# A change to a kernel

A Trainium2 kernel in raw Bass. Each change is traced through the code before it is run; then its result is given, and at the end why.

## The inputs

The reference program's inputs, by name, type and shape:

~~~text
x: float32 [8, 256, 256]
ctx_1024: float32 [8, 256, 256]
mask_BxS2_ff1: float32 [8, 256]
g_xattn: float32 [2]
g_ffn: float32 [2]
L0_ffn_Wg: float32 [256, 16]
L0_ffn_bg: float32 [16]
L0_ffn_W1: float32 [16, 256, 1024]
L0_ffn_b1: float32 [16, 1024]
L0_ffn_W2: float32 [16, 1024, 256]
L0_ffn_b2: float32 [16, 256]
L1_xattn_wq: float32 [256, 256]
L1_xattn_wk: float32 [256, 256]
L1_xattn_wv: float32 [256, 256]
L1_xattn_ln_gamma: float32 [256]
L1_xattn_ln_beta: float32 [256]
L1_xattn_dense_w: float32 [256, 256]
L1_xattn_dense_b: float32 [256]
L1_ffn_rn_g: float32 [256]
L1_ffn_rn_b: float32 [256]
L1_ffn_router_w: float32 [8, 256]
L1_ffn_router_b: float32 [8]
L1_ffn_ln_g: float32 [8, 256]
L1_ffn_ln_b: float32 [8, 256]
L1_ffn_w1: float32 [8, 256, 1024]
L1_ffn_b1: float32 [8, 1024]
L1_ffn_w2: float32 [8, 1024, 256]
L1_ffn_b2: float32 [8, 256]
~~~

## The kernel

This version passes the check below. Parts that the changes do not touch are left out, as marked.

~~~python
from contextlib import ExitStack
import numpy as np
import concourse.bass as bass
from concourse import mybir
F32, BF16, I32, U32 = mybir.dt.float32, mybir.dt.bfloat16, mybir.dt.int32, mybir.dt.uint32
ACT = mybir.ActivationFunctionType
ALU = mybir.AluOpType
AX = mybir.AxisListType
P = 128
B, S, D = 8, 256, 256
NT = B * S // P
H, DH = 16, 16
HU = 8
NU = 2 * B
# ... lines 15 to 19 left out
class Unit:
    def __init__(self, c, reg=None):
        self.c, self.reg = c, reg
    def __add__(self, d):
        return Unit(self.c + d, self.reg)
    def __sub__(self, d):
        return Unit(self.c - d, self.reg)
    def times(self, a, b=0):
        return a * self.c + b if self.reg is None else self.reg * (4 * a) + (a * self.c + b)
    def over4(self, a, b=0):
        return a * (self.c // 4) + b if self.reg is None else self.reg * a + (a * (self.c // 4) + b)
    def tile(self):
        return 2 * (self.c // 2) if self.reg is None else self.reg * 4 + 2 * (self.c // 2)
    def turn(self, m, a):
        k = a * (self.c // m + 1)
        return k if self.reg is None else self.reg * (a * (4 // m)) + k
    def mod(self, m):
        return self.c % m
    def valid(self):
        return self.reg is not None or 0 <= self.c < NU
    def prepared(self):
        return self.reg is not None or 0 <= self.c <= NU
# ... lines 42 to 50 left out
def over_units(e, step, first=-2, last=NU + 2):
    for n in range(first, LOOP_FROM):
# ... lines 53 to 56 left out
    for n in range(LOOP_FROM + 4 * LOOPS, last + 1):
        step(Unit(n))
def attention(nc, top, a, K):
    x_sb, ctx_sb, gates, identf = K["x"], K["ctx"], K["gates"], K["identf"]
    x, ctx_in, g_x, g_f = a["x"], a["ctx_1024"], a["g_xattn"], a["g_ffn"]
    with ExitStack() as ctx:
        sb = lambda n, s, d: ctx.enter_context(nc.sbuf_tensor("a_" + n, s, d))
        ps = lambda n, s, d: ctx.enter_context(nc.psum_tensor(n, s, d))
        sem = top
        stats, mv, vare, mhalf, rstd, nmr = K["ln"]
# ... lines 67 to 102 left out
        s_xw, s_zr, s_nm = sem("s_xw"), sem("s_zr"), sem("s_nm")
# ... lines 104 to 106 left out
        def _(e):
# ... lines 108 to 110 left out
            load(x_sb, x, 0, s_x)
# ... lines 112 to 114 left out
            for i in range(1, NX):
                load(x_sb, x, i, s_x)
            for i in range(1, NX):
                load(ctx_sb, ctx_in, i, s_cx)
            def step(n):
# ... lines 120 to 125 left out
                if u.prepared():
                    r = u.mod(2)
                    wait(e, s_p3, u.times(2, 2))
                    if u.reg is not None or u.c >= 2:
# ... lines 130 to 134 left out
                if u.prepared():
                    wait(e, s_s2, (u - 4).times(4, 4))
                    cnt = 48 * (u.c // 2 + 1) if u.reg is None else u.reg * 96 + 48 * (u.c // 2 + 1)
# ... lines 138 to 144 left out
            over_units(e, step, -2, NU)
            e.wait_ge(s_q6[NU % 4], 96 * (NU // 4 + 1))
# ... lines 147 to 149 left out
        def _(e):
# ... lines 151 to 156 left out
            e.memset(x_sb[:, NT:, :], 0.0).then_inc(s_cst, 1)
# ... lines 158 to 189 left out
            def step(n):
                if n.reg is None and n.c == 1:
                    for i in range(1, NX):
                        e.wait_ge(s_cx[i], 16)
                first = n.reg is None and n.c < 0
                if first:
# ... lines 196 to 210 left out
                if u.prepared():
                    r = u.mod(2)
                    pr = parts[:, r]
                    wait(e, s_r1, u.times(1, 1))
                    e.tensor_copy(pr[:, 2:4, :].rearrange("p s t -> p (s t)"), res[:]).then_inc(s_p2, 1)
                    wait(e, s_p2, u.times(1, 1))
                    e.tensor_tensor(pr[:, 4, :], res[:, 0:S], pr[:, 2, :], ALU.subtract).then_inc(s_p3, 1)
                    e.tensor_tensor(pr[:, 1, :], res[:, S:2 * S], pr[:, 3, :], ALU.subtract).then_inc(s_p3, 1)
                if (n + 2).prepared() and not first:
                    copy_ctx(n + 3)
                if n.valid():
                    r = n.mod(4)
                    wait(e, s_pv, (n - 4).times(2, 3))
                    e.tensor_copy(v32[:, r, :, :, 0:DH].rearrange("p c h d -> p c h d"),
                                  ctx_sb[:, bass.ds(n.tile(), 2), P * n.mod(2):P * n.mod(2) + P].rearrange(
                                      "p c (h d) -> p c h d", d=DH)).then_inc(s_v, 1)
# ... lines 227 to 232 stand in the diff
            e.memset(K["onesf"][:], 1.0).then_inc(s_zr, 1)
            e.wait_ge(s_zr, 4)
            e.affine_select(out=K["tri"][:], in_=K["tri"][:], compare_op=ALU.is_gt, fill=0.0, base=0,
                            pattern=[[1, P]], channel_multiplier=-1).then_inc(s_zr, 1)
            e.wait_ge(s_zr, 5)
        @block.scalar
        def _(e):
            def normalise(n):
                wait(e, s_tt, (n - 2).times(1, 1))
                for c in range(2):
                    t = n.tile() + c
                    e.activation(qn[:, n.mod(2), c:c + 1, :], x_sb[:, bass.ds(t, 1), P * n.mod(2):P * n.mod(2) + P],
                                 ACT.Identity, bias=nmr[:, bass.ds(t, 1)], scale=rstd[:, bass.ds(t, 1)]).then_inc(s_qn, 1)
            def evac(m, g):
                k = m.times(2, g + 1)
                wait(e, s_pv, k)
# ... lines 249 to 255 left out
            def step(n):
                m, u = n - 2, n + 2
                first = n.reg is None and n.c < 0
                if first:
# ... lines 260 to 264 left out
                if u.prepared():
                    wait(e, s_tt, u.times(1, 1))
                    if u.reg is not None or u.c >= 2:
                        v = u - 2
                        cnt = 48 * (v.c // 2 + 1) if v.reg is None else v.reg * 96 + 48 * (v.c // 2 + 1)
# ... lines 270 to 272 left out
                if (n - 1).valid():
                    w = n - 1
                    wait(e, s_mt, w.times(1, 1))
                    if w.reg is not None or w.c >= 2:
# ... lines 277 to 285 left out
                if n.reg is None and n.c == 1:
                    e.wait_ge(s_nm, 4)
                if u.prepared() and not first:
# ... lines 289 to 297 left out
        def _(e):
# ... lines 299 to 302 left out
            def statistics(g):
                sl = slice(4 * g, 4 * g + 4)
                e.wait_ge(s_x[g], 16)
                for t in range(4 * g, 4 * g + 4):
                    e.bn_stats(stats[:, t, :], x_sb[:, t, :]).then_inc(s_dv, 1)
# ... lines 308 to 314 left out
            def norm(m, g):
# ... lines 316 to 318 left out
                e.reciprocal(rz[:], tr[:, :, :, DH]).then_inc(s_xw, 1)
                wait(e, s_xw, m.times(4, 2 * g + 1))
# ... lines 321 to 327 left out
                xs = x_sb[:, bass.ds(m.tile(), 2), c0:c0 + 4 * DH]
                e.tensor_tensor(xs, xs, on[:], ALU.add).then_inc(s_xw, 1)
# ... lines 330 to 338 left out
            def step(n):
# ... lines 340 to 342 left out
                if n.valid():
                    heads(n, 0, 3)
                if u.prepared():
                    wait(e, s_p1, u.times(1, 1))
                    wait(e, s_p3, (u - 1).times(2, 2))
                    e.tensor_tensor(res[:].rearrange("p (s t) -> p s t", s=2), M[:].rearrange("p (s t) -> p s t", s=2),
                                    parts[:, u.mod(2), 0:6:5, :], ALU.subtract).then_inc(s_r1, 1)
                if n.valid():
                    heads(n, 3, 4)
                if (m - 1).valid():
                    norm(m - 1, 1)
                if n.valid():
                    heads(n, 4, 8)
                if n.reg is None and n.c <= 0:
                    statistics(n.c + 3)
                if n.reg is None and n.c <= 1:
# ... lines 359 to 365 stand in the diff
            def split_transposes(u):
                wait(e, s_qn, u.times(2, 2))
                wait(e, s_cu, u.times(1, 1))
                wait(e, s_mte, (u - 4).times(1, 1))
                wait(e, s_r1, u.times(1, 0))
                for s, src in ((0, qn), (1, cu)):
                    for c in range(2):
                        i = e.transpose(M[:, S * s + P * c:S * s + P * c + P], src[:, u.mod(2), c, :], identf[:])
                i.then_inc(s_tt, 1)
            def max_transposes(m):
                wait(e, s_mp, m.times(4, 4))
                wait(e, s_r1, (m + 3).times(1, 1) if (m + 3).prepared() else NU + 1)
                for c in range(2):
                    i = e.transpose(MT[:, c, :], mp[:, m.mod(2), c].rearrange("p f h -> p (f h)"), ident[:])
                i.then_inc(s_mt, 1)
            def pass1(n, h):
# ... lines 382 to 392 left out
            def pass2(m, u):
                r = m.mod(4)
                if u == 0:
                    wait(e, s_m[r], m.over4(16, 16))
                    if m.reg is None and m.c == 0:
# ... lines 398 to 445 left out
    def __init__(self, e, sem, count=0):
        self.e, self.sem, self.count = e, sem, count
# ... lines 448 to 453 left out
E0, CAP = 16, P
E1 = 8
TOK = B * S
PAIRS = 2 * TOK // P
SLOTS = PAIRS + E1 - 1
SKIP = 1 << 16
def clear_rows(e, table, K):
    for i in range(table.shape[0] // 1024):
        e.dma_start(table[i * 1024:(i + 1) * 1024, :].rearrange("(p c) d -> p (c d)", p=P), K["zeros"][:]
                    ).then_inc(K["s_zero"], 16)
        K["n_zero"] += 16
GT = 4
def layer_norm_rows(sem, name, x_sb, out_sb, tmp, twice=False, eps=1e-5, before=None):
    stats, mv, vare, mhalf, rstd, nmr = tmp
    s_st, s_var, s_rs, s_nm, s_out = (sem(name + n) for n in ("_stats", "_var", "_rstd", "_nmr", "_out"))
    groups, powers = NT // GT, 2 if twice else 1
# ... lines 470 to 477 stand in the diff
                for t in tiles:
                    ready = before(e, t)
                e.wait_ge(*ready)
            for t in tiles:
                e.bn_stats(stats[:, t, :], x_sb[:, t, :]).then_inc(s_st, 1)
            done[0] += GT
            e.wait_ge(s_st, done[0])
            for t in tiles:
                e.bn_aggr(mv[:, t, :], stats[:, t, :]).then_inc(s_st, 1)
            done[0] += GT
            e.wait_ge(s_st, done[0])
            e.tensor_scalar(vare[:, cols(g)], mv[:, cols(g), 1], eps, None, ALU.add).then_inc(s_var, 1)
        def again(g):
            e.wait_ge(s_rs, order.index((g, 0)) + 1)
            for other in (rstd[:, cols(g)], rstd[:, cols(g)]):
                e.tensor_tensor(mv[:, cols(g), 1], mv[:, cols(g), 1], other, ALU.mult).then_inc(s_st, 1)
                done[0] += 1
                e.wait_ge(s_st, done[0])
            e.tensor_scalar(vare[:, cols(g)], mv[:, cols(g), 1], eps, None, ALU.add).then_inc(s_var, 1)
        def shift(g):
            e.wait_ge(s_rs, order.index((g, powers - 1)) + 1)
            if twice:
                e.tensor_tensor(rstd[:, cols(g)], rstd[:, cols(g)], stats[:, cols(g), 0], ALU.mult).then_inc(s_st, 1)
# ... lines 501 to 515 stand in the diff
    def act(e, t):
        e.wait_ge(s_nm, t // GT + 1)
        e.activation(out_sb[:, t, :], x_sb[:, t, :], ACT.Identity, bias=nmr[:, t:t + 1], scale=rstd[:, t:t + 1]
                     ).then_inc(s_out, 1)
    def act_ahead(e, t):
        ahead = 6
        for u in range(ahead if t == 0 else 0):
            act(e, u)
        if t + ahead < NT:
            act(e, t + ahead)
    return dve, pool, act_ahead, s_out
def first_max(c, e, lg, ne, mx, w, wm, oh, iw):
    sh = [P, NT, ne]
    c(e.tensor_reduce(mx, lg, axis=AX.X, op=ALU.max))
    c(e.tensor_tensor(w, lg, mx.unsqueeze(2).to_broadcast(sh), ALU.is_equal))
    c(e.tensor_tensor(w, w, iw, ALU.mult))
    c(e.tensor_reduce(wm, w, axis=AX.X, op=ALU.max))
# ... lines 533 to 541 left out
def expert_tiles(nc, sem, pre, K, tiles, rows_dram, y_dram, table, func, cols, affine, load, load_small, then=None):
    w1, w2, s_w1, s_w2, ready = K["w1"], K["w2"], K["s_w1"], K["s_w2"], K["w_ready"]
    WR = len(s_w1)
    with ExitStack() as ctx:
        sb = lambda n, s, d: ctx.enter_context(nc.sbuf_tensor(pre + n, s, d))
        ps = lambda n, s, d: ctx.enter_context(nc.psum_tensor(pre + n, s, d))
        rows = sb("rows", [P, 4, D], F32)
# ... lines 549 to 563 left out
        def has(n):
            return n.reg is not None or 0 <= n.c < tiles
        def each(e, step, first, last):
            for n in range(first, 3):
# ... lines 568 to 571 left out
            for n in range(3 + 4 * loops, last + 1):
                step(Unit(n))
        with nc.Block() as block:
            @block.sync
            def _(e):
# ... lines 577 to 582 left out
                def weights(n, second):
                    if has(n) and (n.reg is not None or n.c >= ready):
                        if second:
# ... lines 586 to 596 left out
                if then is not None:
# ... lines 598 to 601 left out
            def _(e):
                def turn_rows(n):
                    wait(e, s_rw[n.mod(4)], n.over4(16, 16))
                    wait(e, s_te, (n - 2).times(1, 1))
                    for k in range(2):
                        i = e.transpose(T[n.mod(2)][:, P * k:P * k + P], rows[:, n.mod(4), P * k:P * k + P], K["identf"][:])
# ... lines 608 to 639 left out
            def _(e):
# ... lines 641 to 651 left out
                if then is not None:
                    then.store(e)
            @block.vector
            def _(e):
# ... lines 656 to 688 left out
                if then is not None:
                    then.add(e)
            @block.gpsimd
            def _(e):
                def fetch(n):
# ... lines 694 to 696 left out
                    e.indirect_dma_start(rows[:, r], None, rows_dram, bass.IndirectOffsetOnAxis(ap=idx[:, r, 0:1], axis=0),
# ... lines 698 to 712 left out
class AddRows:
    def __init__(self, ctx, nc, sem, y_dram, weights, x_sb, out):
        self.y_dram, self.weights, self.x_sb, self.out = y_dram, weights, x_sb, out
# ... lines 716 to 725 left out
    def add(self, e):
        n = len(self.weights)
        for t in range(NT):
            if t % 2 == 0:
                e.wait_ge(self.s_g[t // 2], 16 * n)
            for k in range(n):
                if k:
                    e.wait_ge(self.s_c, t * n + k)
                e.scalar_tensor_tensor(self.x_sb[:, t, :], self.yg[:, k, t, :], self.weights[k][:, t:t + 1],
                                       self.x_sb[:, t, :], ALU.mult, ALU.add).then_inc(self.s_c, 1)
    def store(self, e):
        for t in range(0, NT, 2):
            e.wait_ge(self.s_c, (t + 2) * len(self.weights))
            e.dma_start(self.out.rearrange("b (c p) d -> p (b c) d", p=P)[:, t:t + 2, :], self.x_sb[:, t:t + 2, :]
# ... lines 740 to 744 left out
def store_rows(e, rows_dram, src, s_ln, s):
    for g in range(NT // GT):
        e.wait_ge(s_ln, GT * g + GT)
        e.dma_start(rows_dram.rearrange("(t p) d -> p t d", p=P)[:, GT * g:GT * g + GT, :], src[:, GT * g:GT * g + GT, :]
# ... lines 749 to 752 left out
def list_scaled(e, rhs, part, token_tile, s):
    if part is not None:
# ... lines 755 to 758 left out
def list_products(e, lists, oh_pos, rhs, first, last):
    for t in range(NT):
        i = e.matmul(lists, oh_pos[:, t, :], rhs[:, t].rearrange("p a n -> p (a n)"), start=(first and t == 0),
                     stop=(last and t == NT - 1))
    return i
def list_table(c, e, table, lists, n, f, ii):
    used, part, tile = (lists[:, n * i:n * i + n] for i in range(3))
    c(e.tensor_copy(f[:, 0, :], part))
    c(e.scalar_tensor_tensor(f[:, 0, :], tile, float(P), f[:, 0, :], ALU.mult, ALU.add))
    c(e.scalar_tensor_tensor(f[:, 1, :], used, -float(SKIP), f[:, 0, :], ALU.mult, ALU.add))
    c(e.tensor_scalar(table[:, :, 1], f[:, 1, :], float(SKIP), None, ALU.add))
    c(e.tensor_copy(ii, f[:, 0, :]))
    c(e.tensor_scalar(table[:, :, 0], ii, TOK - 1, None, ALU.bitwise_and))
def switch_layer(nc, sem, a, K):
    x_sb, gates = K["x"], K["gates"]
    with ExitStack() as ctx:
        sb = lambda n, s, d: ctx.enter_context(nc.sbuf_tensor("b_" + n, s, d))
        gk = K["gk0"]
        table = sb("table", [P, E0, 2], I32)
        b1T = sb("b1T", [P, E0 * NJ], F32)
        s_par, s_b1, s_rt, s_sc, s_sd = (sem("b_" + n) for n in ("par", "b1", "rt", "sc", "scaled"))
# ... lines 780 to 786 stand in the diff
            xT = sb2("xT", [P, 4, 2, 2, P], F32)
            lg, w, iw, ex = (sb2(n, [P, NT, E0], F32) for n in ("lg", "w", "iw", "ex"))
            oh = sb2("oh", [P, NT, E0], BF16)
            place = sb2("place", [P, P], F32)
            part, ttile = sb2("part", [P, NT], F32), sb2("ttile", [P, NT], F32)
            ohp = sb2("ohp", [P, NT, P], BF16)
            rhs = sb2("rhs", [P, NT, 3, E0], BF16)
            lf = sb2("lf", [P, 2, E0], F32)
            li = sb2("li", [P, E0], I32)
            t1 = sb2("t1", [P, 8, NT], F32)
            T = [ps2(f"T{i}", [P, 2, 2, P], F32) for i in range(4)]
            L = ps2("L", [P, 512], F32)
# ... lines 799 to 805 stand in the diff
            with nc.Block() as block:
                @block.sync
                def _(e):
                    e.dma_start(wg[:], a["L0_ffn_Wg"].rearrange("(k p) e -> p k e", p=P)).then_inc(s_par, 16)
                    e.dma_start(bg[:], a["L0_ffn_bg"].rearrange("(o n) -> o n", o=1).to_broadcast([P, E0])).then_inc(s_par, 16)
                    e.dma_start(b1r[:], a["L0_ffn_b1"].rearrange("e (j i) -> (e j) i", i=P)).then_inc(s_par, 16)
                    store_rows(e, K["rows"], xn, s_ln, s_sc)
                    for n in range(K["w_ready"]):
                        load_w0(e, a, Unit(n), 0, K["w1"][:, n], K["s_w1"][n])
                        load_w0(e, a, Unit(n), 1, K["w2"][:, n], K["s_w2"][n])
                    e.wait_ge(s_sc, 16 * (NT // GT))
                    e.wait_ge(K["s_zero"], K["n_zero"])
                @block.gpsimd
                def _(e):
# ... lines 820 to 826 stand in the diff
                def _(e):
                    def logits(u):
                        e.wait_ge(s_te, u + 1)
                        for t in range(2):
                            for k in range(2):
                                i = e.matmul(Lv[:, 2 * u + t, :], xT[:, u % 4, t, k, :], wg[:, k, :], start=(k == 0), stop=(k == 1))
                        i.then_inc(s_l, 1)
                    e.wait_ge(s_par, 48)
                    for u in range(NT // 2):
                        e.wait_ge(s_ln, 2 * u + 2)
                        wait(e, s_te, u - 3)
                        for t in range(2):
                            for k in range(2):
                                i = e.transpose(T[u % 4][:, t, k, :], xn[:, 2 * u + t, P * k:P * k + P], K["identf"][:])
                        i.then_inc(s_t, 1)
                        if u >= 2:
# ... lines 843 to 845 left out
                    e.transpose(T[0][:, 0, 0, :], b1r[:], K["identf"][:]).then_inc(s_b1, 1)
                    e.wait_ge(s_r2, AT_OH)
                    prefix_counts(e, Cv, oh, E0, K["tri"], K["onesb"]).then_inc(s_cn, 1)
                    e.wait_ge(s_rt, 2)
                    e.wait_ge(s_sd, 2)
                    list_products(e, L[:, 256:256 + 3 * E0], ohp, rhs, True, True).then_inc(s_cn, 1)
                @block.scalar
                def _(e):
                    for t in range(NT):
                        ln_act(e, t)
                    e.wait_ge(s_b1, 1)
                    e.activation(b1T[:], T[0][:, 0, 0, :], ACT.Copy).then_inc(s_b1, 1)
                    e.wait_ge(s_r2, AT_EX)
                    e.activation(ex[:], ex[:], ACT.Exp).then_inc(s_ex, 1)
                    e.wait_ge(s_io, 4)
                    e.wait_ge(s_rt, 1)
# ... lines 862 to 868 stand in the diff
                        e.tensor_copy(xT[:, u % 4], T[u % 4][:]).then_inc(s_te, 1)
                    e.wait_ge(s_l, NT // 2)
                    e.wait_ge(s_io, N_IO)
                    e.wait_ge(s_par, N_PAR)
                    c = Chain(e, s_r2)
                    mx, wm, pos, keep, sl, g, se = (t1[:, i, :] for i in range(7))
                    c(e.tensor_tensor(lg[:], Lv, bg[:].unsqueeze(1).to_broadcast([P, NT, E0]), ALU.add))
                    first_max(c, e, lg[:], E0, mx, w[:], wm, oh[:], iw[:])
                    assert c.count == AT_OH
                    c(e.tensor_tensor(ex[:], lg[:], mx.unsqueeze(2).to_broadcast([P, NT, E0]), ALU.subtract))
                    assert c.count == AT_EX
                    e.wait_ge(s_cn, 1)
                    c(e.tensor_tensor(w[:], Cv, oh[:], ALU.mult))
                    c(e.tensor_reduce(pos, w[:], axis=AX.X, op=ALU.add))
                    c(e.tensor_scalar(keep, pos, float(CAP), None, ALU.is_lt))
                    r = Chain(e, s_rt)
# ... lines 885 to 892 left out
        def load(e, n, second, dst, s, free):
            free()
            load_w0(e, a, n, second, dst, s)
# ... lines 896 to 898 left out
        expert_tiles(nc, sem, "e0_", K, E0, K["rows"], K["y0"], table, ACT.Relu, NJ, False, load, load_small)
def load_w0(e, a, n, second, dst, s):
    if second:
# ... lines 902 to 905 left out
def linear_attention(nc, sem, a, K):
    x_sb, ctx_sb, gates = K["x"], K["ctx"], K["gates"]
# ... lines 908 to 910 left out
    with ExitStack() as ctx:
        sb = lambda n, s, d=F32: ctx.enter_context(nc.sbuf_tensor("c_" + n, s, d))
# ... lines 913 to 919 left out
        xn = sb("xn", [P, NT, D])
        xT = sb("xT", [P, 2, 2, 2, P])
        qkv = sb("qkv", [P, NT, W3 + 2])
        tmp = sb("tmp", [P, 2, W3])
# ... lines 924 to 937 left out
        mv2 = sb("mv2", [P, 2, 2])
# ... lines 939 to 947 left out
        s_y0, s_add = [sem(f"c_y0{i}") for i in range(NT // GT)], sem("c_add")
        def add_expert(e, t):
            e.wait_ge(s_y0[t // GT], 16)
            e.scalar_tensor_tensor(x_sb[:, t, :], y0[:, t, :], K["gk0"][:, t:t + 1], x_sb[:, t, :], ALU.mult, ALU.add
                                   ).then_inc(s_add, 1)
            return s_add, t + 1
        ln_dve, ln_pool, ln_act, s_ln = layer_norm_rows(sem, "c_ln", x_sb, xn, K["ln"], before=add_expert)
        (s_t, s_tx, s_p, s_sq, s_bn, s_ap, s_af, s_dv) = (sem("c_" + n) for n in ("t", "tx", "p", "sq", "bn", "ap", "af", "dv"))
        s_fin, s_qv, s_gw, s_rl, s_mk = (sem("c_" + n) for n in ("fin", "qv", "gw", "rl", "mk"))
        s_kv, s_bd, s_qt, s_qe, s_at, s_an, s_ot, s_oe, s_dd, s_db, s_d2, s_s2 = (
# ... lines 958 to 1025 left out
        def attend_scalar(e, last_tiles):
            for t in range(NT + LAG + 2):
# ... lines 1028 to 1039 left out
                if 0 <= u < NT:
                    e.wait_ge(s_d2, 4 * u + 2)
                    e.activation(rs2[:, u % 2], mv2[:, u % 2, 1:2], ACT.Sqrt, bias=epsc[:]).then_inc(s_s2, 1)
        def attend_vector(e, last_tile):
# ... lines 1044 to 1059 left out
                    i = e.tensor_tensor(att[:, t % 4, P * h:P * h + P].rearrange("p (h d) -> p h d", d=DH),
                                        AT[r][:, h, 0:P].rearrange("p (h d) -> p h d", d=DH),
                                        zr[:, r, h, :].unsqueeze(2).to_broadcast([P, HU, DH]), ALU.mult)
                i.then_inc(s_an, 1)
            def dense_stats(t):
                e.wait_ge(s_dd, t + 1)
                e.bn_stats(st2[:, t % 2, :], DN[t % 2][:, 0:D]).then_inc(s_d2, 1)
                e.wait_ge(s_d2, 4 * t + 1)
                e.bn_aggr(mv2[:, t % 2, :], st2[:, t % 2, :]).then_inc(s_d2, 1)
            def dense_norm(t):
                r = t % 2
                e.wait_ge(s_d2, 4 * t + 2)
                e.scalar_tensor_tensor(dn[:, r], DN[r][:, 0:D], mv2[:, r, 0:1], gamg[:], ALU.subtract, ALU.mult).then_inc(s_db, 1)
                e.wait_ge(s_s2, t + 1)
                e.reciprocal(rs2[:, r], rs2[:, r]).then_inc(s_d2, 1)
                e.wait_ge(s_d2, 4 * t + 3)
# ... lines 1076 to 1081 stand in the diff
            for t in range(NT + LAG + 2):
                if t % 2 == 0 and t // 2 + 1 < B:
                    block_diag(t // 2 + 1)
                if 0 <= t - 1 < NT:
                    divide(t - 1)
                if 0 <= t - LAG - 2 < NT:
                    dense_stats(t - LAG - 2)
                    dense_norm(t - LAG - 2)
        with nc.Block() as block:
            @block.sync
            def _(e):
                for g in range(NT // GT):
                    e.dma_start(y0[:, GT * g:GT * g + GT, :], K["y0"].rearrange("(t p) d -> p t d", p=P)[:, GT * g:GT * g + GT, :]
                                ).then_inc(s_y0[g], 16)
                for i, n in enumerate(("wq", "wk", "wv")):
                    e.dma_start(wqkv[:, :, D * i:D * i + D], a["L1_xattn_" + n].rearrange("(k p) n -> p k n", p=P)).then_inc(s_w, 16)
# ... lines 1098 to 1105 left out
            def _(e):
# ... lines 1107 to 1110 left out
                                  pattern=[[-DH, HU]], channel_multiplier=1))
                c(e.affine_select(out=headm[:], in_=headm[:], compare_op=ALU.is_ge, fill=0.0, base=DH - 1,
                                  pattern=[[DH, HU]], channel_multiplier=-1))
                c(e.tensor_copy(mask[:, 0:P].rearrange("p (h d) -> p h d", d=DH), headm[:].unsqueeze(2).to_broadcast([P, HU, DH])))
                c(e.tensor_copy(mask[:, P:HW], headm[:]))
                c(e.memset(qkv[:, :, 2 * D + P:2 * D + P + 1], 1.0))
                c(e.memset(qkv[:, :, W3 + 1:W3 + 2], 1.0))
                ln_pool(e)
                e.wait_ge(s_w, 16 * 8)
                e.wait_ge(s_gw, 2)
                for t in range(NT):
                    r = t % 2
                    q = tmp[:, r, 0:D]
                    e.wait_ge(s_ap, t + 1)
                    c2 = Chain(e, s_af, 3 * t)
                    c2(e.tensor_tensor(q, q, gam[:], ALU.mult))
# ... lines 1127 to 1132 stand in the diff
                    r = t % 2
                    e.wait_ge(s_tx, t + 1)
                    wait(e, s_ap, t - 1)
                    wait(e, s_qv, 4 * (t - 2) + 2)
                    for k in range(2):
                        e.matmul(PQ[r][:, 0:D], xT[:, r, 0, k, :], wqkv[:, k, 0:D], start=(k == 0), stop=(k == 1))
                    for k in range(2):
                        i = e.matmul(PK[r][:], xT[:, r, 1, k, :], wqkv[:, k, D:W3], start=(k == 0), stop=(k == 1))
                    i.then_inc(s_p, 1)
                e.wait_ge(s_w, 16 * 8)
                for t in range(NT):
                    r = t % 2
                    e.wait_ge(s_ln, t + 1)
                    wait(e, s_tx, t - 1)
                    for k in range(2):
                        e.transpose(TX[r][:, k, :], xn[:, t, P * k:P * k + P], K["identf"][:])
# ... lines 1149 to 1156 left out
            def _(e):
# ... lines 1158 to 1167 left out
                def apply(t):
# ... lines 1169 to 1171 left out
                    e.activation(tmp[:, r, 0:D], PQ[r][:, 0:D], ACT.Identity, bias=nr3[:, r, 0:1], scale=rs3[:, r, 0:1]).then_inc(s_ap, 1)
                def masked(t):
# ... lines 1174 to 1176 left out
                    e.activation(qkv[:, t, 2 * D:2 * D + 2 * (P + 1)].rearrange("p (h w) -> p h w", w=P + 1)[:, :, 0:P],
                                 tmp[:, r, 2 * D:W3].rearrange("p (h w) -> p h w", w=P), ACT.Copy, scale=em[:, t:t + 1]).then_inc(s_fin, 1)
                for t in range(NT):
                    ln_act(e, t)
# ... lines 1181 to 1191 left out
            def _(e):
                ln_dve(e)
                e.wait_ge(s_w, 16 * 8)
                e.wait_ge(s_cc, 8)
                def stats_of(t):
                    r = t % 2
                    e.wait_ge(s_p, t + 1)
                    for i, src in enumerate((PQ[r][:, 0:D], PK[r][:, 0:D], PK[r][:, D:2 * D])):
# ... lines 1200 to 1203 left out
                def scaled(t):
# ... lines 1205 to 1209 left out
                    e.scalar_tensor_tensor(tmp[:, r, D:2 * D], PK[r][:, 0:D], mv3[:, r, 1, 0:1], gam[:], ALU.subtract, ALU.mult).then_inc(s_qv, 1)
                    e.wait_ge(s_dv, 2 * t + 1)
                    e.scalar_tensor_tensor(nr3[:, r, :], mv3[:, r, :, 0], -1.0, rs3[:, r, :], ALU.mult, ALU.mult).then_inc(s_dv, 1)
                    e.scalar_tensor_tensor(tmp[:, r, 2 * D:W3], PK[r][:, D:2 * D], mv3[:, r, 2, 0:1], gam[:], ALU.subtract, ALU.mult).then_inc(s_qv, 1)
                def shifted(t):
                    r = t % 2
                    for i, n in ((1, 1), (2, 2)):
                        e.wait_ge(s_qv, 4 * t + n)
                        e.scalar_tensor_tensor(tmp[:, r, D * i:D * i + D], tmp[:, r, D * i:D * i + D], rs3[:, r, i:i + 1],
                                               bet[:], ALU.mult, ALU.add).then_inc(s_qv, 1)
                def rectified(t):
                    e.wait_ge(s_af, 3 * t + 2)
                    e.wait_ge(s_qv, 4 * t + 4)
                    e.tensor_scalar(qkv[:, t, 0:2 * D], tmp[:, t % 2, 0:2 * D], 0.0, EPS_K, ALU.max, ALU.add).then_inc(s_rl, 1)
# ... lines 1224 to 1234 left out
def top2_layer(nc, sem, a, K, out):
    x_sb, gates = K["x"], K["gates"]
    N_COL = NJ + 4
    R_B1, R_G, R_B, R_W, R_RG, R_RB, R_END = 0, 64, 80, 96, 112, 114, 116
    with ExitStack() as ctx:
        sb = lambda n, s, d=F32: ctx.enter_context(nc.sbuf_tensor("d_" + n, s, d))
# ... lines 1241 to 1244 left out
        s_par, s_rt, s_sc, s_et = sem("d_par"), sem("d_rt"), sem("d_sc"), sem("d_et")
        s_sd = [sem("d_scaled_act"), sem("d_scaled_pool")]
        def entry(e, n, k, top):
            return e.value_load(etab[0:1, k, bass.ds(n.times(1), 1)], min_val=0, max_val=top)
        def load(e, n, second, dst, s, free):
            x, new = entry(e, n, 0, E1 - 1), entry(e, n, 1, 1)
            if second:
                src = a["L1_ffn_w2"].rearrange("e (j p) d -> p (e j) d", p=P)[:, bass.ds(x * NJ, NJ), :]
            else:
                src = a["L1_ffn_w1"].rearrange("e (k p) f -> p (e k) f", p=P)[:, bass.ds(x * 2, 2), :]
            free()
            e.dma_start(dst, src, **({} if n.reg is None and n.c < 2 else {"cond": new})).then_inc(s, 16)
        def load_small(e, n, col, s_col, b2, s_b2):
            x = entry(e, n, 0, E1 - 1)
            e.dma_start(col, par[:, bass.ds(x, 1), :]).then_inc(s_col, 16)
            e.dma_start(b2, a["L1_ffn_b2"][bass.ds(x, 1), :].to_broadcast([P, D])).then_inc(s_b2, 16)
# ... lines 1261 to 1267 stand in the diff
            xT = sb2("xT", [P, 4, 2, 2, P])
            lg, w, iw, cb, oh2f = (sb2(n, [P, NT, E1]) for n in ("lg", "w", "iw", "cb", "oh2f"))
            oh = [sb2(f"oh{i}", [P, NT, E1]) for i in range(2)]
            both = sb2("both", [P, NT, E1], BF16)
            asum = sb2("asum", [P, E1], BF16)
            t1 = sb2("t1", [P, 8, NT])
            t8 = sb2("t8", [P, 6, E1])
            i8 = sb2("i8", [P, 2, E1], I32)
            HALF = (SLOTS + 1) // 2
            sf = sb2("sf", [P, 2 * HALF, E1])
            sg = sb2("sg", [P, SLOTS, E1])
            es = sb2("es", [P, 2, SLOTS])
            place = sb2("place", [P, P])
            part, ttile = sb2("part", [P, NT]), [sb2(f"ttile{i}", [P, NT]) for i in range(2)]
            si = sb2("si", [P, 2, NT], I32)
            stl, spos = sb2("stl", [P, 2, NT]), sb2("spos", [P, 2, NT])
            ohp = [sb2(f"ohp{i}", [P, NT, P], BF16) for i in range(2)]
            rhs = [sb2(f"rhs{i}", [P, NT, 3, SLOTS], BF16) for i in range(2)]
            lf = sb2("lf", [P, 2, SLOTS])
            li = sb2("li", [P, SLOTS], I32)
            T = [ps2(f"T{i}", [P, 2, 2, P]) for i in range(4)]
# ... lines 1289 to 1295 stand in the diff
            with nc.Block() as block:
                @block.sync
                def _(e):
                    half = lambda n: a["L1_ffn_" + n].rearrange("e (k i) -> (e k) i", i=P)
                    e.dma_start(raw[R_B1:R_G, :], a["L1_ffn_b1"].rearrange("e (j i) -> (e j) i", i=P)).then_inc(s_par, 16)
                    e.dma_start(raw[R_G:R_B, :], half("ln_g")).then_inc(s_par, 16)
                    e.dma_start(raw[R_B:R_W, :], half("ln_b")).then_inc(s_par, 16)
                    e.dma_start(raw[R_W:R_RG, :], half("router_w")).then_inc(s_par, 16)
                    e.dma_start(raw[R_RG:R_RB, :], a["L1_ffn_rn_g"].rearrange("(k i) -> k i", i=P)).then_inc(s_par, 16)
                    e.dma_start(raw[R_RB:R_END, :], a["L1_ffn_rn_b"].rearrange("(k i) -> k i", i=P)).then_inc(s_par, 16)
                    e.dma_start(rb[:], a["L1_ffn_router_b"].rearrange("(o n) -> o n", o=1).to_broadcast([P, E1])).then_inc(s_par, 16)
                    store_rows(e, K["rows"], z, s_ln, s_sc)
                    e.wait_ge(s_et, 1)
                    for n in range(2):
                        load(e, Unit(n), 0, K["w1"][:, n], K["s_w1"][n], lambda: None)
                        load(e, Unit(n), 1, K["w2"][:, n], K["s_w2"][n], lambda: None)
                    e.wait_ge(s_sc, 16 * (NT // GT))
                @block.gpsimd
                def _(e):
                    e.iota(iw[:], pattern=[[0, NT], [-1, E1]], base=E1, channel_multiplier=0,
                           allow_small_or_imprecise_dtypes=True).then_inc(s_io, 1)
                    number_rows(e, place, part, ttile[0], 0, s_io)
                    e.iota(ttile[1][:], pattern=[[1, NT]], base=NT, channel_multiplier=0,
# ... lines 1319 to 1325 stand in the diff
                @block.tensor
                def _(e):
                    def logits(u):
                        e.wait_ge(s_te, u + 1)
                        for t in range(2):
                            for k in range(2):
                                i = e.matmul(Lv[:, 2 * u + t, :], xT[:, u % 4, t, k, :], colT[:, R_W + k:R_RG:2], start=(k == 0), stop=(k == 1))
                        i.then_inc(s_l, 1)
                    e.wait_ge(s_par, 16 * 7)
                    e.transpose(G[:, 0:R_END], raw[:], K["identf"][0:R_END, 0:R_END]).then_inc(s_cl, 1)
                    e.wait_ge(s_cl, 2)
                    for u in range(NT // 2):
                        e.wait_ge(s_ln, 2 * u + 2)
                        wait(e, s_te, u - 3)
                        for t in range(2):
                            for k in range(2):
                                i = e.transpose(T[u % 4][:, t, k, :], z[:, 2 * u + t, P * k:P * k + P], K["identf"][:])
# ... lines 1343 to 1352 left out
                        for q in range(2):
                            e.wait_ge(s_sd[q], k + 1)
                        i = list_products(e, L[:, 256:256 + 3 * SLOTS], ohp[k], rhs[k], k == 0, k == 1)
                    i.then_inc(s_cn, 1)
                @block.scalar
                def _(e):
                    e.wait_ge(s_cl, 1)
                    e.activation(colT[:], G[:, 0:R_END], ACT.Copy).then_inc(s_cl, 1)
                    e.wait_ge(s_cl, 2)
                    for t in range(NT):
                        ln_act(e, t)
                    e.wait_ge(s_r2, AT_DIFF)
                    e.activation(t1[:, 5, :], t1[:, 4, :], ACT.Exp).then_inc(s_ex, 1)
                    e.wait_ge(s_io, 6)
                    for k in range(2):
                        e.wait_ge(s_rt, 2 * k + 1)
# ... lines 1369 to 1375 stand in the diff
                    for u in range(NT // 2):
                        e.wait_ge(s_t, u + 1)
                        wait(e, s_l, u - 3)
                        for k in range(2):
                            i = e.tensor_scalar(xT[:, u % 4, :, k, :], T[u % 4][:, :, k, :], colT[:, R_RG + k:R_RG + k + 1],
                                                colT[:, R_RB + k:R_RB + k + 1], ALU.mult, ALU.add)
                        i.then_inc(s_te, 1)
                    e.wait_ge(s_l, NT // 2)
                    e.wait_ge(s_io, N_IO)
                    e.wait_ge(s_par, N_PAR)
                    c = Chain(e, s_r2)
                    m1, m2, wm, s1, dif, ed, pp = (t1[:, i, :] for i in range(7))
                    tf, endt, base, one8 = (t8[:, i, :] for i in range(4))
                    sh = [P, NT, E1]
                    c(e.tensor_tensor(lg[:], Lv, rb[:].unsqueeze(1).to_broadcast([P, NT, E1]), ALU.add))
                    first_max(c, e, lg[:], E1, m1, w[:], wm, oh[0][:], iw[:])
# ... lines 1392 to 1435 left out
        expert_tiles(nc, sem, "e1_", K, SLOTS, K["rows"], K["y1"], table, ACT.Gelu, N_COL, True, load, load_small,
                     AddRows(ctx, nc, sem, K["y1"], gk, x_sb, out))
# ... lines 1438 to 1445 left out
class Phase:
# ... lines 1447 to 1453 left out
    def __exit__(self, *error):
        if error[0] is None:
            self.nc.clear_and_free_semaphores(self.held)
            self.nc.all_engine_barrier()
def program(nc, a, out):
    with ExitStack() as ctx:
        sb = lambda n, s, d: ctx.enter_context(nc.sbuf_tensor(n, s, d))
        sem = lambda n: ctx.enter_context(nc.semaphore(n))
        K = {"x": sb("x_sb", [P, NT + 2, D], F32), "ctx": sb("ctx_sb", [P, NT + 2, D], F32),
             "gates": sb("gates", [P, 8], F32)}
        for q in (mybir.EngineType.Pool, mybir.EngineType.SP):
            TICKS[q] = ctx.enter_context(nc.semaphore(f"tick_{len(TICKS)}"))
        K["identf"] = sb("identf", [P, P], F32)
        K["onesf"] = sb("onesf", [1, P], F32)
        K["onesb"] = sb("onesb", [P, P], BF16)
        K["tri"] = sb("tri", [P, P], BF16)
        K["ln"] = (sb("stats", [P, NT, 6], F32), sb("mv", [P, NT, 2], F32), sb("vare", [P, NT], F32),
                   sb("mhalf", [P, NT], F32), sb("rstd", [P, NT + 2], F32),
                   sb("nmr", [P, NT + 2], F32))
        K["gk0"] = sb("gk0", [P, NT], F32)
        K["rows"] = nc.dram_tensor("rows", [TOK, D], F32, kind="Internal").ap()
        K["y0"] = nc.dram_tensor("y0", [TOK, D], F32, kind="Internal").ap()
        K["y1"] = nc.dram_tensor("y1", [2 * TOK, D], F32, kind="Internal").ap()
# ... lines 1477 to 1482 stand in the diff
                attention(nc, phase, a, K)
            with Phase(nc) as phase:
                switch_layer(nc, phase, a, K)
        with Phase(nc) as sem:
            linear_attention(nc, sem, a, K)
        with Phase(nc) as sem, expert_weights(nc, sem, "w1_", K, 2):
            top2_layer(nc, sem, a, K, out)
NAMES = ["x", "ctx_1024", "mask_BxS2_ff1", "g_xattn", "g_ffn", "L0_ffn_Wg", "L0_ffn_bg", "L0_ffn_W1", "L0_ffn_b1",
         "L0_ffn_W2", "L0_ffn_b2", "L1_xattn_wq", "L1_xattn_wk", "L1_xattn_wv", "L1_xattn_ln_gamma",
         "L1_xattn_ln_beta", "L1_xattn_dense_w", "L1_xattn_dense_b", "L1_ffn_rn_g", "L1_ffn_rn_b",
         "L1_ffn_router_w", "L1_ffn_router_b", "L1_ffn_ln_g", "L1_ffn_ln_b", "L1_ffn_w1", "L1_ffn_b1",
         "L1_ffn_w2", "L1_ffn_b2"]
def kernel(**inputs):
    import concourse.bacc as bacc
    from concourse.bass_utils import run_bass_kernel_spmd as run
    nc = bacc.Bacc("TRN2", target_bir_lowering=False, num_devices=1)
# ... lines 1499 to 1504 left out
~~~

## The check

Each version is built for the chip and then run in the instruction-level simulator with its race detector on. The run must end, and the outputs must be finite and agree with the reference within bounds. A version can fail by a data race, a semaphore race, a deadlock, NaN or inf, wrong values, a read of memory that it has not written, or a refusal by the build. The simulator fills memory that was never written with NaN and refuses most reads of bytes that still belong to an earlier tile.

## Change 1, to the kernel above

~~~diff
--- before.py
+++ after.py
@@ -227,6 +227,7 @@
                 if n.reg is None and n.c <= 0:
                     rsqrt(n.c + 3)
             over_units(e, step, -2, NU)
+            K["ln_b"][0][1](e)
             e.memset(K["zeros"][:], 0.0).then_inc(s_zr, 1)
             e.memset(K["onesb"][:], 1.0).then_inc(s_zr, 1)
             e.memset(K["tri"][:], 1.0).then_inc(s_zr, 1)
@@ -359,7 +360,12 @@
                     e.memset(k6[KR:KM, n.c + 2].rearrange("p h t -> p (h t)").bitcast(F32), BF16_ONES).then_inc(s_ones, 1)
                 if n.reg is None and n.c == 2:
                     e.wait_ge(s_tg, 2)
+                if n.reg is None and 15 <= n.c <= 17:
+                    e.wait_ge(s_xw, 4 * (n.c - 3))
+                    K["ln_b"][0][0](e, n.c - 15, n.c - 15)
             over_units(e, step)
+            e.wait_ge(s_xw, 4 * NU)
+            K["ln_b"][0][0](e, 3, 3)
         @block.tensor
         def _(e):
             e.wait_ge(s_cst, 18)
@@ -470,8 +476,8 @@
     order = [(g, 0) for g in range(groups)] if not twice else (
         [(0, 0)] + [v for g in range(1, groups) for v in ((g, 0), (g - 1, 1))] + [(groups - 1, 1)])
     cols = lambda g: slice(GT * g, GT * g + GT)
-    def dve(e):
-        done = [0]
+    done = [0]
+    def dve(e, first=0, last=groups + powers - 1):
         def measure(g):
             tiles = range(GT * g, GT * g + GT)
             if before is not None:
@@ -501,15 +507,16 @@
                 done[0] += 1
                 e.wait_ge(s_st, done[0])
             e.scalar_tensor_tensor(nmr[:, cols(g)], mv[:, cols(g), 0], -1.0, rstd[:, cols(g)], ALU.mult, ALU.mult).then_inc(s_nm, 1)
-        for i in range(groups + powers):
+        for i in range(first, last + 1):
             if i < groups:
                 measure(i)
             if twice and 0 <= i - 1 < groups:
                 again(i - 1)
             if 0 <= i - powers < groups:
                 shift(i - powers)
-    def pool(e):
-        for i, (g, second) in enumerate(order):
+    def pool(e, first=0, last=len(order) - 1):
+        for i in range(first, last + 1):
+            g, second = order[i]
             e.wait_ge(s_var, i + 1)
             e.tensor_tensor(stats[:, cols(g), 0] if second else rstd[:, cols(g)], vare[:, cols(g)], mhalf[:, cols(g)],
                             ALU.pow).then_inc(s_rs, 1)
@@ -780,7 +787,6 @@
         with ExitStack() as c2:
             sb2 = lambda n, s, d: c2.enter_context(nc.sbuf_tensor("b_" + n, s, d))
             ps2 = lambda n, s, d: c2.enter_context(nc.psum_tensor("b_" + n, s, d))
-            xn = sb2("xn", [P, NT, D], F32)
             wg = sb2("wg", [P, 2, E0], F32)
             bg = sb2("bg", [P, E0], F32)
             b1r = sb2("b1r", [P, P], F32)
@@ -799,7 +805,7 @@
             C = ps2("C", [P, 512], F32)
             Lv = L[:, 0:NT * E0].rearrange("p (t e) -> p t e", e=E0)
             Cv = C[:, 0:NT * E0].rearrange("p (t e) -> p t e", e=E0)
-            ln_dve, ln_pool, ln_act, s_ln = layer_norm_rows(sem, "b_ln", x_sb, xn, K["ln"])
+            (ln_dve, _, ln_act, s_ln), xn = K["ln_b"]
             s_t, s_te, s_l, s_cn, s_ex, s_r2, s_io = (sem("b_" + n) for n in ("t", "te", "l", "cn", "ex", "r2", "io"))
             N_PAR, N_IO = 48, 4
             AT_OH, AT_EX = 6, 7
@@ -820,7 +826,6 @@
                     e.iota(iw[:], pattern=[[0, NT], [-1, E0]], base=E0, channel_multiplier=0,
                            allow_small_or_imprecise_dtypes=True).then_inc(s_io, 1)
                     number_rows(e, place, part, ttile, 0, s_io)
-                    ln_pool(e)
                     e.wait_ge(s_rt, 1)
                     list_scaled(e, rhs, None, ttile, s_sd)
                 @block.tensor
@@ -862,7 +867,7 @@
                     list_scaled(e, rhs, part, None, s_sd)
                 @block.vector
                 def _(e):
-                    ln_dve(e)
+                    ln_dve(e, 4)
                     for u in range(NT // 2):
                         e.wait_ge(s_t, u + 1)
                         wait(e, s_l, u - 3)
@@ -1076,6 +1081,9 @@
                 e.wait_ge(s_db, t + 1)
                 e.wait_ge(s_af, 3 * NT)
                 e.scalar_tensor_tensor(x_sb[:, t, :], dn[:, r], rs2[:, r], x_sb[:, t, :], ALU.mult, ALU.add).then_inc(s_d2, 1)
+                if t % GT == GT - 1:
+                    e.wait_ge(s_d2, 4 * t + 4)
+                    K["ln_d"][0][0](e, t // GT, t // GT)
             s_z = sem("c2_z")
             block_diag(0)
             last_tile()
@@ -1127,6 +1135,7 @@
                     c2(e.tensor_tensor(q, q, bet[:], ALU.add))
                     e.wait_ge(s_ln, t + 1)
                     c2(e.tensor_tensor(x_sb[:, t, :], x_sb[:, t, :], betg[:], ALU.add))
+                K["ln_d"][0][1](e, 0, 2 * (NT // GT) - 2)
             @block.tensor
             def _(e):
                 def proj(t):
@@ -1261,7 +1270,6 @@
         with ExitStack() as c2:
             sb2 = lambda n, s, d=F32: c2.enter_context(nc.sbuf_tensor("d_" + n, s, d))
             ps2 = lambda n, s, d=F32: c2.enter_context(nc.psum_tensor("d_" + n, s, d))
-            z = sb2("z", [P, NT, D])
             raw = sb2("raw", [R_END, P])
             colT = sb2("colT", [P, R_END])
             rb = sb2("rb", [P, E1])
@@ -1289,7 +1297,7 @@
             L, C, G = ps2("L", [P, 512]), ps2("C", [P, 512]), ps2("G", [P, 512])
             Lv = L[:, 0:NT * E1].rearrange("p (t e) -> p t e", e=E1)
             Cv = C[:, 0:NT * E1].rearrange("p (t e) -> p t e", e=E1)
-            ln_dve, ln_pool, ln_act, s_ln = layer_norm_rows(sem, "d_ln", x_sb, z, K["ln"], twice=True)
+            (ln_dve, ln_pool, ln_act, s_ln), z = K["ln_d"]
             s_t, s_te, s_l, s_cn, s_ex, s_r2, s_io, s_cl = (sem("d_" + n) for n in ("t", "te", "l", "cn", "ex", "r2", "io", "cl"))
             N_PAR, N_IO = 16 * 7, 6
             AT_BOTH, AT_DIFF = 15, 16
@@ -1319,7 +1327,7 @@
                            allow_small_or_imprecise_dtypes=True).then_inc(s_io, 1)
                     e.iota(sf[:], pattern=[[1, HALF], [HALF, 2], [0, E1]], base=0, channel_multiplier=0,
                            allow_small_or_imprecise_dtypes=True).then_inc(s_io, 1)
-                    ln_pool(e)
+                    ln_pool(e, 2 * (NT // GT) - 1)
                     for k in range(2):
                         e.wait_ge(s_rt, 2 * k + 1)
                         list_scaled(e, rhs[k], None, ttile[k], s_sd[1])
@@ -1369,7 +1377,7 @@
                         list_scaled(e, rhs[k], part, None, s_sd[0])
                 @block.vector
                 def _(e):
-                    ln_dve(e)
+                    ln_dve(e, 4)
                     e.wait_ge(s_cl, 2)
                     for dst, r0, n in ((0, R_B1, NJ), (NJ, R_G, 2), (NJ + 2, R_B, 2)):
                         e.tensor_copy(par[:, :, dst:dst + n], colT[:, r0:r0 + n * E1].rearrange("p (e n) -> p e n", n=n)).then_inc(s_cl, 1)
@@ -1477,6 +1485,11 @@
         K["s_zero"] = sem("s_zero")
         K["n_zero"] = 0
         K["zeros"] = sb("zeros", [P, 2048], F32)
+        tmp = (sb("stats2", [P, NT, 6], F32), sb("mv2", [P, NT, 2], F32), sb("vare2", [P, NT], F32), K["ln"][3],
+               sb("rstd2", [P, NT], F32), sb("nmr2", [P, NT], F32))
+        rows = sb("rows_sb", [P, NT, D], F32)
+        K["ln_b"] = layer_norm_rows(sem, "b_ln", K["x"], rows, tmp), rows
+        K["ln_d"] = layer_norm_rows(sem, "d_ln", K["x"], rows, tmp, twice=True), rows
         with expert_weights(nc, sem, "w0_", K, 4):
             K["w_ready"] = 4
             with Phase(nc) as phase:
~~~

### Trace

1. The diff in order.
- Pool in `attention`: `K["ln_b"][0][1](e)` between `over_units` and the `zeros` memset. It waits `s_var`, reads `vare2` and `mhalf`, writes `rstd2`, increments `s_rs`.
- Vector in `attention`: at n.c = 15, 16, 17 a wait on `s_xw`, then the b_ln dve part with i = 0, 1, 2; i = 3 after the loop.
- `layer_norm_rows`: `done` moves out of `dve`; `dve` and `pool` gain ranges.
- `switch_layer`: `xn` comes from `K["ln_b"]`, `ln_pool` goes, and `ln_dve(e, 4)` stays.
- `linear_attention`: Vector runs d_ln i = t // 4 after tiles 3, 7, 11 and 15; Pool runs items 0 to 6.
- `top2_layer`: `z` is the shared buffer, with `ln_pool(e, 7)` and `ln_dve(e, 4)`.
- `program`: `stats2`, `mv2`, `vare2`, `rstd2`, `nmr2`, `rows_sb`, and ten program-level semaphores.

2. Ranges of b_ln. NT = 16 and GT = 4 give groups = 4; powers = 1. The default last is 4, so the old range(5) is kept for c_ln. The split calls run i = 0, 1, 2, 3, then range(4, 5). i = 0 measures group 0; i = 1 measures 1 and shifts 0; i = 2 measures 2 and shifts 1; i = 3 measures 3 and shifts 2; i = 4 shifts 3. Each piece runs once. `done` persists between calls: 4, 8, then 12, 16, up to 32. That matches `s_st`, which `sem` at program level owns and `Phase` does not hold. A `done` restarting at 0 would have made the waits stale; the new placement avoids this.

3. Are the x tiles final when measured? `n.tile()` is 2*(c//2), and the column half is c % 2, so units 2j and 2j+1 write tiles 2j and 2j+1. Group 0 needs units 0 to 3, group 1 units 4 to 7, group 2 units 8 to 11, group 3 units 12 to 15. `norm` waits `m.times(4, 2 * g + 1)` after its reciprocal and increments again at the residual add, so each unit adds 4 to `s_xw`. At n.c = 15 the wait is 48 (units 0 to 11), at 16 it is 52, at 17 it is 56 (units 0 to 13). After the loop it is 64, all units. Every group is covered. The Trainium skill's page on VectorE says that the DRAIN does not make a same-engine read after write safe; here the semaphore wait does it.

4. Can those waits be met on the queue? The vector step issues `norm(m - 1, 1)`, and the last step is 18, where unit 15 must finish, so m = n - 2. At n = 15, `norm(12, 1)` is already issued, giving at least 52 increments against 48. At n = 17 unit 14 is issued, at least 60 against 56. After step 18, 64 against 64. No wait is ahead of its own producer.

5. Do steps 15 to 17 occur outside the register loop? `LOOP_FROM` and `LOOPS` are left out. The n.c == 2 test with `n.reg is None` puts the loop start at 3 or later. Loop units count as valid always, and `u = n + 2` must stay at or below 16, so the loop cannot sensibly cover n = 15. The tail then begins at 15 or earlier. A missed call would break the layer, but the printed bounds point the other way.

6. Does Vector deadlock with Pool? At n = 16, `shift(0)` waits `s_rs` >= 1. Pool reaches b_ln only after its own step 16. Pool's printed waits: `s_r1` with u at most 16, value 17; `s_p2`; and at n = 15 `(n - 4).times(2, 3)`, that is `s_pv` >= 25, the first half of unit 12. Vector has by then issued all heads up to unit 15, all its `res` subtractions, and norms past unit 12, so what TensorE needs for unit 12 is already supplied. No printed Pool wait needs Vector step 17 or 18. Lines 196 to 210 are left out.

7. Pool then waits `s_var` 1, 2, 3, 4. The fourth comes from Vector i = 3, which first waits `s_xw` 64 and later `s_rs` 3. Pool item 2 needs only `s_var` 3, from i = 2, so the chain advances: var 1, rs 1, var 2, rs 2, var 3, rs 3, var 4, rs 4. In i = 3 Vector issues `measure(3)` before `shift(2)`, so neither engine needs the other's later work.

8. The memsets of `zeros`, `onesb`, `tri` and `onesf` now come after b_ln on Pool. They still give 4 increments before `wait_ge(s_zr, 4)`, and the affine_select the fifth. Could a consumer of `s_zr` be needed by unit 15? The memsets already stood behind Pool's whole loop. Sync's wait on `s_q6` for the final units precedes its left-out tail lines, where such a consumer would fit. No printed line on TensorE, ScalarE or Vector waits `s_zr` in the attention body.

9. `switch_layer`: `ln_dve(e, 4)` only does `shift(3)`, with `s_rs` at 4 already. `s_nm` stands at 3 and becomes 4; `act` for tiles 12 to 15 waits 4. Tiles 0 to 11 read `nmr2` and `rstd2` written before the barrier. `rows_sb` is written by ScalarE, then stored under `s_ln` and transposed under `s_ln`, both the returned b_ln `s_out`. The removed Pool call had all four items; they now run in attention.

10. d_ln, twice = True: order is (0,0), (1,0), (0,1), (2,0), (1,1), (3,0), (2,1), (3,1). Vector's `vare2` updates: i = 0 gives (0,0); i = 1 gives (1,0), (0,1); i = 2 gives (2,0), (1,1); i = 3 gives (3,0), (2,1). That is 7, the same order as Pool's items 0 to 6. In phase d, i = 4 does `again(3)`, which waits `s_rs` >= 6, already met, and raises `s_var` to 8; then `shift(2)` waits 7. Pool item 7 waits 8 and gives 8; i = 5 does `shift(3)`, waiting 8. Complete.

11. Tile readiness in phase c: `dense_norm(t)` adds the third and fourth `s_d2` increments, the fourth being the x write. The new wait 4t + 4 at t = 3 is 16, covering tiles 0 to 3. At t = 15 it is 64. Pool's `betg` addition to x is complete by `s_af` >= 3 * NT, already waited before the x write.

12. Could Pool sit in a different block from `attend_vector`? The call is in left-out lines. The vector part waits `s_af` 3 * NT itself and takes a `last_tile` callback, which belongs to the first block's vector body. Pool's printed call follows its tile loop, which has given all 48 `s_af` increments, so it can serve `s_rs` when `again(0)` asks at t = 7. No cycle.

13. Shared scratch: b_ln's last reads of `nmr2` and `rstd2` by ScalarE end in the switch phase; d_ln's first `stats2` write is in phase c, after `all_engine_barrier`. `c_ln` uses `K["ln"]`, with only `mhalf` in common, and that is only read by Pool. ScalarE writes `rows_sb` for d_ln in phase d only. `linear_attention`'s own buffer is named `c_mv2`, so the plain `mv2` does not clash.

14. Operands: Pool pow works in SBUF; slices stay within 16 columns, and `rstd2` has exactly 16, while `act` reads t up to 15. Space grows by 16384 + 384 + 128 + 3*64 = 17088 bytes per partition where `xn` or `z` was not live before. The attention totals and its semaphore count, up by ten, cannot be formed from the printed lines.

15. Weighing: no certain fault. The riskiest new access is the `bn_stats` of x tiles inside attention, closed by `e.wait_ge(s_xw, 4 * (n.c - 3))` and `4 * NU`. What remains is a space or semaphore limit in the attention or expert phases, then a hidden Pool wait. The forecast is a pass.

Verdict before the run: it passes the check (chance of passing: 80 in 100).

### Result

The version passed the check.

## Why change 1 passed

A near version deadlocked:

~~~text
DeadlockException: Deadlock detected!
simulate(): machine quiescent with 6 timeline(s) still parked — deadlock:
  Core 0: PL waits for DVE, DVE waits for PL.
  The program has branches, so an instruction said to be still to come may never run.
  Core 0: PL is stuck at I-4459 (TensorTensor, kernel.py:520): d_ln_var (Sem109) is 7 and must be >= 8. DVE I-6601 (TensorScalarPtr, kernel.py:502) would add 1, but comes 6 instructions after I-6254, where DVE is stuck.
[cut]
~~~

From that version to this one:

~~~diff
--- before.py
+++ after.py
@@ -515,6 +515,7 @@
             if 0 <= i - powers < groups:
                 shift(i - powers)
-    def pool(e):
-        for i, (g, second) in enumerate(order):
+    def pool(e, first=0, last=len(order) - 1):
+        for i in range(first, last + 1):
+            g, second = order[i]
             e.wait_ge(s_var, i + 1)
             e.tensor_tensor(stats[:, cols(g), 0] if second else rstd[:, cols(g)], vare[:, cols(g)], mhalf[:, cols(g)],
@@ -1135,5 +1136,5 @@
                     e.wait_ge(s_ln, t + 1)
                     c2(e.tensor_tensor(x_sb[:, t, :], x_sb[:, t, :], betg[:], ALU.add))
-                K["ln_d"][0][1](e)
+                K["ln_d"][0][1](e, 0, 2 * (NT // GT) - 2)
             @block.tensor
             def _(e):
@@ -1297,5 +1298,5 @@
             Lv = L[:, 0:NT * E1].rearrange("p (t e) -> p t e", e=E1)
             Cv = C[:, 0:NT * E1].rearrange("p (t e) -> p t e", e=E1)
-            (ln_dve, _, ln_act, s_ln), z = K["ln_d"]
+            (ln_dve, ln_pool, ln_act, s_ln), z = K["ln_d"]
             s_t, s_te, s_l, s_cn, s_ex, s_r2, s_io, s_cl = (sem("d_" + n) for n in ("t", "te", "l", "cn", "ex", "r2", "io", "cl"))
             N_PAR, N_IO = 16 * 7, 6
@@ -1327,4 +1328,5 @@
                     e.iota(sf[:], pattern=[[1, HALF], [HALF, 2], [0, E1]], base=0, channel_multiplier=0,
                            allow_small_or_imprecise_dtypes=True).then_inc(s_io, 1)
+                    ln_pool(e, 2 * (NT // GT) - 1)
                     for k in range(2):
                         e.wait_ge(s_rt, 2 * k + 1)
~~~

The easiest place to break is the split of d_ln across the phase boundary. Its order has 8 items: (0,0), (1,0), (0,1), (2,0), (1,1), (3,0), (2,1), (3,1). In `linear_attention`, Vector runs i = 0 to 3, which increments `s_var` 1 + 2 + 2 + 2 = 7 times. The eighth comes from `again(3)` at i = 4, which is issued by `ln_dve(e, 4)` in `top2_layer`.

The line that keeps this right is `K["ln_d"][0][1](e, 0, 2 * (NT // GT) - 2)`. Pool stops after item 6, whose `e.wait_ge(s_var, i + 1)` asks for 7. Then `ln_pool(e, 2 * (NT // GT) - 1)` runs item 7 in the next phase, where the eighth increment is issued.

The near version called `K["ln_d"][0][1](e)` in `linear_attention`, so Pool ran all 8 items there. Its message fits: PL is stuck with `d_ln_var` at 7 and needing 8, and the DVE instruction that would add 1, I-6601, comes 6 instructions after I-6254, where DVE is stuck waiting for PL. The message does not say what I-6254 is. It is likely the wait at the end of the block or phase, such as `all_engine_barrier`.

The deciding rule comes from the code and the message: a wait placed before a point where both engines meet cannot be fed by an increment issued after it.

On a chip. No chip run of this version is shown, and a pass in the simulator leaves that open.

The trace in hindsight. The forecast was right. Step 10 decided it: it matched Vector's 7 `s_var` increments in the earlier phase with Pool items 0 to 6, and item 7 with `again(3)`. 

Step 5 inferred the loop bounds. Step 6 had lines 196 to 210 left out, step 8 Sync's tail, step 12 the call of `attend_vector`, and step 14 the totals. The pass settles for this build that SBUF and the ten added semaphores fit, and that no hidden wait deadlocks in the simulator. It also settles that the calls at n.c = 15 to 17 are issued, since otherwise the layer could not finish correctly. Step 15 named the `bn_stats` reads as the riskiest; the near run shows the item count at the phase boundary was as delicate.

To carry over. When a helper with paired semaphore waits on two engines is split across a phase boundary, count the increments each engine issues before the boundary and check that the other engine's last wait there asks for no more than that count.
